# A change to a kernel

A Trainium2 kernel in Tile for eight cores. Each change is traced through the code before it is run; then its result is given, and at the end why.

## The inputs

From the reference program:

~~~python
kernel_name = 'mk_decoder_postln_d1_seqx_r4_f30bfd'
~~~

The reference program's inputs, by name, type and shape, before any split over the cores:

~~~text
x: bfloat16 [4, 512, 256]
ctx_1024: bfloat16 [4, 64, 256]
L0_attn_w_q: bfloat16 [256, 256]
L0_attn_w_k: bfloat16 [256, 256]
L0_attn_w_v: bfloat16 [256, 256]
L0_attn_w_o: bfloat16 [256, 256]
L0_xattn_wq: bfloat16 [256, 256]
L0_xattn_bq: bfloat16 [256]
L0_xattn_wk: bfloat16 [256, 256]
L0_xattn_bk: bfloat16 [256]
L0_xattn_wv: bfloat16 [256, 256]
L0_xattn_bv: bfloat16 [256]
L0_xattn_wo: bfloat16 [256, 256]
L0_xattn_bo: bfloat16 [256]
L0_ffn_router_w: bfloat16 [8, 256]
L0_ffn_w1: bfloat16 [8, 1024, 256]
L0_ffn_w2: bfloat16 [8, 256, 1024]
~~~

## The kernel

This version passes the check below. Lines that stand in the diff are not repeated here, as marked.

~~~python
import concourse.bass as bass
import concourse.tile as tile
from concourse import mybir
from concourse.masks import make_identity
BF = mybir.dt.bfloat16
F32 = mybir.dt.float32
I32 = mybir.dt.int32
ALU = mybir.AluOpType
ACT = mybir.ActivationFunctionType
AX = mybir.AxisListType
ET = mybir.EngineType
EIGHT = ("core_a", "core_b", "hbm")
FOUR = ("core_a", "core_b")
def input_shard_spec():
    return {
        "x": (FOUR, None, None),
        "ctx_1024": (FOUR, None, None),
        "L0_ffn_w1": (EIGHT, None, None),
        "L0_ffn_w2": (EIGHT, None, None),
    }
def kernel(tc, ins, outs):
    nc = tc.nc
# ... lines 23 to 29 stand in the diff
        def psS():
            return P.tile([128, 1024], F32, name="ps_s", tag="s", bufs=2)
# ... lines 32 to 38 stand in the diff
        xown = W.tile([128, 2, 256], BF, name="xown")
        sw = W.tile([128, 4, 2, 256], BF, name="sw")
        xw = W.tile([128, 4, 2, 256], BF, name="xw")
        w1n = W.tile([128, 8, 256], BF, name="w1n")
        w2n = W.tile([128, 2, 1024], BF, name="w2n")
        ctxn = W.tile([64, 256], BF, name="ctxn")
        rwn = W.tile([8, 256], BF, name="rwn")
        bqk = W.tile([128, 2, 2], BF, name="bqk")
        bv = W.tile([1, 256], BF, name="bv")
        bob = W.tile([128, 256], BF, name="bob")
        def ldw(eng, dst, i, n):
            eng.dma_start(out=dst[:, i], in_=ins[n].rearrange("(c p) d -> p c d", p=128))
        ldw(A, sw, 1, "L0_attn_w_k")
        ldw(A, sw, 0, "L0_attn_w_q")
        for i in range(2):
            nc.sync.dma_start(out=xin[:, 2 * i:2 * i + 2, :], in_=x[0, 256 * i:256 * i + 256, :].rearrange("(c p) d -> p c d", p=128))
        A.preload_act_table_set("natural_log_exp_and_others")
        A.dma_start(out=w1n[:], in_=ins["L0_ffn_w1"][0].rearrange("(c p) d -> p c d", p=128))
        nc.sync.dma_start(out=w2n[:], in_=ins["L0_ffn_w2"][0].rearrange("(c p) d -> p c d", p=128))
        ldw(nc.sync, sw, 2, "L0_attn_w_v")
        ldw(nc.sync, sw, 3, "L0_attn_w_o")
        nc.sync.dma_start(out=xown[:], in_=x[0, bass.ds(half * 256, 256), :].rearrange("(c p) d -> p c d", p=128))
        nc.sync.dma_start(out=ctxn[:], in_=ctx[0])
        for i, n in ((1, "k"), (2, "v"), (0, "q"), (3, "o")):
            nc.sync.dma_start(out=xw[:, i], in_=ins["L0_xattn_w" + n].rearrange("(c p) d -> p c d", p=128))
        for i, n in enumerate(("q", "k")):
            nc.sync.dma_start(out=bqk[:, i], in_=ins["L0_xattn_b" + n].rearrange("(c p) -> p c", p=128))
        nc.sync.dma_start(out=bv[:], in_=ins["L0_xattn_bv"].rearrange("(o d) -> o d", o=1))
        nc.sync.dma_start(out=bob[:], in_=ins["L0_xattn_bo"].rearrange("(o d) -> o d", o=1).to_broadcast([128, 256]))
        nc.sync.dma_start(out=rwn[:], in_=ins["L0_ffn_router_w"][:, :])
        junk = W.tile([128, 512], BF, name="junk")
        V.memset(junk[:], 0.0)
# ... lines 71 to 111 stand in the diff
        ones = W.tile([128, 128], BF, name="ones")
        G.memset(ones[:], 1.0)
        v2b = W.tile([128, 8, 2, 17], BF, name="v2b")
# ... lines 115 to 142 stand in the diff
        k2T = W.tile([128, 2, 64], BF, name="k2T")
        k2b = W.tile([128, 2, 8, 64], BF, name="k2b")
        bqf = W.tile([128, 2, 2], F32, name="bqf")
        x2 = W.tile([128, 2, 256], BF, name="x2")
# ... lines 147 to 153 stand in the diff
        rall = [W.tile([128, 8, 256], BF, name=f"rall{t}") for t in range(2)]
        def transposes(ps, srcs, w=128):
            for i, s in enumerate(srcs):
                p = s.shape[0]
                PE.transpose(ps[:s.shape[1], i * w:i * w + p], s, ident[:p, :p])
        def swtr(i, copy):
            ps = psM(BF)
            transposes(ps, [sw[:, i, t, c * 128:(c + 1) * 128] for c in range(2) for t in range(2)])
            copy(swT[:, i].rearrange("p c d -> p (c d)"), ps[:, 0:512])
        def xtr(i, copy):
# ... lines 164 to 207 stand in the diff
            r = rec[:, kind * 2 + t, h0:h0 + n]
            V.reciprocal(r, v[:, :, 16])
            V.tensor_tensor(a.rearrange("p (h d) -> p h d", d=16), v[:, :, 0:16], r.unsqueeze(2).to_broadcast([128, n, 16]), op=ALU.mult)
# ... lines 211 to 222 stand in the diff
                norm(po[:, 0:136], at[t][:, c * 128:(c + 1) * 128], t, 0, c * 8, 8)
        def avT(t, c):
            pt = psO(BF)
            transposes(pt, [at[t][:, c * 128:(c + 1) * 128]])
            V.tensor_copy(aT[t][:, c, :], pt[:, 0:128])
        def ln(src, resid, dst, on_act=False):
            r = S.tile([128, 256], F32, name="ln_r")
            V.tensor_tensor(r[:], src, resid, op=ALU.add)
            st = S.tile([128, 6], F32, name="ln_st")
            V.bn_stats(st[:], r[:])
            mv = S.tile([128, 2], F32, name="ln_mv")
            V.bn_aggr(mv[:], st[:])
            rs = S.tile([128, 1], F32, name="ln_rs")
            if on_act:
# ... lines 237 to 247 stand in the diff
            x1 = S.tile([128, 256], BF, name="x1")
            ln(ps[:, 0:256], xown[:, t, :], x1[:], t == 1)
            x1b = S.tile([128, 256], F32, name="x1b")
            G.tensor_tensor(x1b[:], x1[:], bob[:], op=ALU.add)
            yield
            pt = pool(BF)
            transposes(pt, [x1[:, 0:128], x1[:, 128:256]])
            x1T = S.tile([128, 2, 128], BF, name="x1T")
            V.tensor_copy(x1T[:].rearrange("p a b -> p (a b)"), pt[:, 0:256])
            yield
            pq = pool()
            for c in range(2):
                for k in range(2):
                    PE.matmul(pq[:, c * 128:c * 128 + 128], xw[:, 0, k, c * 128:(c + 1) * 128], x1T[:, k, :], start=k == 0, stop=k == 1)
            q2T = S.tile([128, 2, 128], BF, name="q2T")
            e2 = S.tile([128, 8, 128], BF, name="e2")
            for c in range(2):
                V.tensor_scalar(q2T[:, c, :], pq[:, c * 128:c * 128 + 128], bqf[:, 0, c:c + 1], None, op0=ALU.add)
            yield
            for c in range(2):
                px = pool()
                for j in range(4):
# ... lines 270 to 297 stand in the diff
            V.tensor_copy(lg[:], pr[:, 0:8])
            m8 = S.tile([128, 8], F32, name="m8")
            V.max(m8[:], lg[:])
# ... lines 301 to 377 stand in the diff
            V.tensor_copy(wown[j // 2][:, j % 2 * 1024:(j % 2 + 1) * 1024], ps[:])
        def xprep():
            ps = psM(BF)
            for c in range(2):
                PE.transpose(ps[:, c * 64:c * 64 + 64], ctxn[:, c * 128:(c + 1) * 128], ident[0:64, 0:64])
                PE.transpose(ps[:, 128 + c * 8:136 + c * 8], rwn[:, c * 128:(c + 1) * 128], ident[0:8, 0:8])
            V.tensor_copy(ctxT[:].rearrange("p a b -> p (a b)"), ps[:, 0:128])
            V.tensor_copy(rwT[:].rearrange("p a b -> p (a b)"), ps[:, 128:144])
            G.tensor_copy(bqf[:], bqk[:])
            yield
            ps = psM()
            for c in range(2):
                for k in range(2):
                    PE.matmul(ps[:, c * 64:c * 64 + 64], xw[:, 1, k, c * 128:(c + 1) * 128], ctxT[:, k, :], start=k == 0, stop=k == 1)
                V.tensor_scalar(k2T[:, c, :], ps[:, c * 64:c * 64 + 64], bqf[:, 1, c:c + 1], None, op0=ALU.add)
                G.tensor_tensor(k2b[:, c], k2T[:, c, :].unsqueeze(1).to_broadcast([128, 8, 64]), rowm[:].unsqueeze(2).to_broadcast([128, 8, 64]), op=ALU.mult)
            yield
            ps = psM()
            for r in range(2):
                o = ps[r * 64:r * 64 + 64, 0:256]
                for k in range(2):
                    PE.matmul(o, ctxT[:, k, :], xw[:, 2, k, :], start=k == 0, stop=False)
                PE.matmul(o, ones[0:1, 0:64], bv[:], start=False, stop=True)
                pv = o.rearrange("p (s r d) -> p s r d", s=8, r=2)
                V.tensor_copy(v2b[r * 64:r * 64 + 64, :, r, 0:16], pv[:, :, r, :])
            yield
        def vprep():
            swtr(2, V.tensor_copy)
            yield
            for g in range(2):
                ps = psM()
                for i in range(2):
                    kt = 2 * g + i
                    for k in range(2):
                        PE.matmul(ps[:, i * 256:i * 256 + 256], xT[:, k, kt * 128:(kt + 1) * 128], swT[:, 2, k, :], start=k == 0, stop=k == 1)
                V.tensor_copy(va[:, 2 * g:2 * g + 2, :, 0:16], ps[:].rearrange("p (t h d) -> p t h d", t=2, d=16))
                yield
        def bcast(i):
            with tc.collective(replica_groups=[list(range(8))], shared_outs=[wall[i][:]], sems=1, stream=f"w{i}") as cc:
                (recv,) = cc.sems
                inc = cc.remote_dma_broadcast_einops(wall[i][:], wown[i][:], remote_sem=recv, repeat="R p f -> S p R f")
                cc.wait_inc(recv, inc, acquire=[wall[i][:]])
        step = lambda g, n=1: [next(g, None) for _ in range(n)]
# ... lines 421 to 446 stand in the diff
                    flipw(i, w2s[i - 2])
                    if i == 3:
                        bcast(1)
# ... lines 450 to 556 stand in the diff
                cc.wait_inc(recv, inc, acquire=[rall[t][:]])
            nc.sync.dma_start(out=of[:, :, t, :], in_=rall[t][:])
~~~

## The check

Each version is built for the chip and then run in the instruction-level simulator with its race detector on. The run must end, and the outputs must be finite and agree with the reference within bounds. A version can fail by a data race, a semaphore race, a deadlock, NaN or inf, wrong values, a read of memory that it has not written, or a refusal by the build. The simulator fills memory that was never written with NaN and refuses most reads of bytes that still belong to an earlier tile. Tile gives a tile its slot at its first write; tiles of one tag take their slots in the order in which the code first writes them, while other ready work may be reordered; a deadlock over slots is found when the kernel is built.

## Change 1, to the kernel above

~~~diff
--- before.py
+++ after.py
@@ -23,7 +23,6 @@
     out = outs[0]
     x, ctx = ins["x"], ins["ctx_1024"]
     half = nc.sync.partition_id() % 2
-    qoff = (nc.tensor.partition_id() % 2) * 256
     V, A, G, PE = nc.vector, nc.scalar, nc.gpsimd, nc.tensor
     with tc.tile_pool(name="w", bufs=1) as W, tc.tile_pool(name="s", bufs=2) as S, tc.tile_pool(name="e", bufs=8) as E, \
             tc.tile_pool(name="h", bufs=6) as H, tc.tile_pool(name="p", bufs=1, space=bass.MemoryType.PSUM) as P:
@@ -32,7 +31,9 @@
         def psM(dt=F32):
             return P.tile([128, 512 if dt == F32 else 1024], dt, name="ps_m", tag="m", bufs=2)
         def psO(dt=F32):
-            return P.tile([128, 512 if dt == F32 else 1024], dt, name="ps_o", tag="o", bufs=2)
+            return P.tile([128, 512 if dt == F32 else 1024], dt, name="ps_o", tag="o", bufs=1)
+        def psA():
+            return P.tile([128, 512], F32, name="ps_a", tag="a", bufs=1)
         def psL(dt=F32):
             return P.tile([128, 1024 if dt == F32 else 2048], dt, name="ps_l", tag="s", bufs=2)
         xin = W.tile([128, 4, 256], BF, name="xin")
@@ -71,41 +72,26 @@
         def warm(ps, n, lhsT, rhs):
             for _ in range(n):
                 PE.matmul(ps, lhsT, rhs, start=True, stop=True)
-        warm(psS()[:, 0:512], 8, junk[:, 0:128], junk[:])
+        ident = W.tile([128, 128], BF, name="ident")
+        make_identity(nc, ident[:])
         pi = W.tile([128, 1], I32, name="pi")
         G.iota(pi[:], pattern=[[0, 1]], base=0, channel_multiplier=1)
-        ident = W.tile([128, 128], BF, name="ident")
-        make_identity(nc, ident[:])
-        cg = W.tile([128, 8, 16], F32, name="cg")
-        G.iota(cg[:], pattern=[[1, 8], [0, 16]], base=0, channel_multiplier=0, allow_small_or_imprecise_dtypes=True)
+        cg = W.tile([128, 8], F32, name="cg")
+        G.iota(cg[:], pattern=[[1, 8]], base=0, channel_multiplier=0, allow_small_or_imprecise_dtypes=True)
         pg = W.tile([128, 1], I32, name="pg")
         V.tensor_scalar(pg[:], pi[:], 4, None, op0=ALU.logical_shift_right)
-        pgx = W.tile([128, 1], I32, name="pgx")
-        V.tensor_scalar(pgx[:], pg[:], 1, None, op0=ALU.bitwise_xor)
-        pb = W.tile([128, 1], I32, name="pb")
-        V.tensor_scalar(pb[:], pg[:], 1, None, op0=ALU.bitwise_and)
-        pgf = W.tile([128, 2], F32, name="pgf")
-        V.tensor_copy(pgf[:, 0:1], pg[:])
-        V.tensor_copy(pgf[:, 1:2], pgx[:])
-        msk = W.tile([128, 2], F32, name="msk")
-        V.tensor_copy(msk[:, 1:2], pb[:])
-        V.tensor_scalar(msk[:, 0:1], pb[:], -1.0, 1.0, op0=ALU.mult, op1=ALU.add)
-        omsk = W.tile([128, 2], F32, name="omsk")
-        V.tensor_scalar(omsk[:], msk[:], -0.0625, 0.0625, op0=ALU.mult, op1=ALU.add)
-        mhalf = W.tile([128, 2], F32, name="mhalf")
-        V.tensor_scalar(mhalf[:], msk[:], -0.5, None, op0=ALU.mult)
-        bswm = W.tile([128, 2, 128], BF, name="bswm")
-        cgf = cg[:].rearrange("p a b -> p (a b)")
-        for par in range(2):
-            V.tensor_scalar(bswm[:, par, :], cgf, pgf[:, 1:2], mhalf[:, par:par + 1], op0=ALU.is_equal, op1=ALU.mult)
-        rowm = W.tile([128, 8], BF, name="rowm")
-        V.tensor_scalar(rowm[:], cg[:, :, 0], pgf[:, 0:1], None, op0=ALU.is_equal)
+        pgf = W.tile([128, 1], F32, name="pgf")
+        V.tensor_copy(pgf[:], pg[:])
+        rowm = W.tile([128, 8], F32, name="rowm")
+        V.tensor_scalar(rowm[:], cg[:], pgf[:], None, op0=ALU.is_equal)
+        shift = W.tile([128, 1], F32, name="shift")
+        G.memset(shift[:], -76.0)
         nhalf = W.tile([128, 1], F32, name="nhalf")
         G.memset(nhalf[:], -0.5)
         epst = W.tile([128, 1], F32, name="epst")
         G.memset(epst[:], 1e-5)
-        kc = W.tile([1, 6], I32, name="kc")
-        for i, v in enumerate((1, 128, 2, 8, 4, 256)):
+        kc = W.tile([1, 4], I32, name="kc")
+        for i, v in enumerate((1, 128, 2, 8)):
             G.memset(kc[:, i:i + 1], v)
         va = W.tile([128, 4, 16, 17], BF, name="va")
         G.memset(va[:, :, :, 16:17], 1.0)
@@ -115,28 +101,25 @@
         G.memset(v2b[:], 0.0)
         G.memset(v2b[0:64, :, 0, 16:17], 1.0)
         G.memset(v2b[64:128, :, 1, 16:17], 1.0)
+        ebase = W.tile([128, 8], F32, name="ebase")
+        G.memset(ebase[:], 2.718281828459045)
         tri = W.tile([128, 128], F32, name="tri")
         G.iota(tri[:], pattern=[[1, 128]], base=0, channel_multiplier=-1, allow_small_or_imprecise_dtypes=True)
         ups = W.tile([128, 128], BF, name="ups")
-        V.tensor_scalar(ups[:], tri[:], 0.0, None, op0=ALU.is_gt)
+        G.tensor_scalar(ups[:], tri[:], 0.0, None, op0=ALU.is_gt)
         iof = W.tile([128, 128], F32, name="iof")
         G.iota(iof[:], pattern=[[1, 128]], base=1, channel_multiplier=0, allow_small_or_imprecise_dtypes=True)
         io1 = W.tile([128, 128], BF, name="io1")
-        V.tensor_copy(io1[:], iof[:])
-        NY = 3
-        yS = [W.tile([128, 4, 128], BF, name=f"yS{i}") for i in range(NY)]
+        G.tensor_copy(io1[:], iof[:])
+        NY, NH = 3, 3
+        yS = [W.tile([128, 2, 128], BF, name=f"yS{i}") for i in range(NY)]
         for i in range(NY):
             G.memset(yS[i][:], 0.0)
         xT = W.tile([128, 2, 512], BF, name="xT")
         swT = W.tile([128, 4, 2, 256], BF, name="swT")
-        kT = W.tile([128, 2, 2, 512], BF, name="kT")
-        qT = W.tile([128, 2, 2, 256], BF, name="qT")
-        qz = W.tile([128, 2, 2, 4, 256], BF, name="qz")
-        V.memset(qz[:, 0].rearrange("p a b c -> p (a b c)"), 0.0)
-        G.memset(qz[:, 1].rearrange("p a b c -> p (a b c)"), 0.0)
-        aq = W.tile([128, 2, 256], BF, name="aq")
+        kT = W.tile([128, 2, 512], BF, name="kT")
         qs = W.tile([128, 2, 256], BF, name="qs")
-        blk = W.tile([128, 2, 2, 128], BF, name="blk")
+        qz = W.tile([128, 2, 8, 256], BF, name="qz")
         rec = W.tile([128, 4, 16], F32, name="rec")
         ctxT = W.tile([128, 2, 64], BF, name="ctxT")
         rwT = W.tile([128, 2, 8], BF, name="rwT")
@@ -147,7 +130,7 @@
         Pm = W.tile([128, 2, 8, 128], BF, name="Pm")
         ws = W.tile([128, 2, 8], F32, name="ws")
         GT = W.tile([128, 2, 8, 128], BF, name="GT")
-        xg = W.tile([128, 8, 2, 2, 128], BF, name="xg")
+        xg = W.tile([128, 2, 8, 2, 128], BF, name="xg")
         wown = [W.tile([128, 2048], BF, name=f"wown{i}") for i in range(2)]
         wall = [W.tile([128, 8, 2048], BF, name=f"wall{i}") for i in range(2)]
         res = W.tile([128, 2, 256], BF, name="res")
@@ -164,44 +147,32 @@
             ps = psL(BF)
             transposes(ps, [xin[:, 2 * i + t, c * 128:(c + 1) * 128] for c in range(2) for t in range(2)])
             copy(xT[:, :, i * 256:i * 256 + 256], ps[:, 0:512].rearrange("p (c q) -> p c q", c=2))
-        pks, pqs = {}, {}
+        pqs = {}
         def qproj(c):
             pqs[c] = pq = psO()
             for k in range(2):
                 PE.matmul(pq[:, 0:256], swT[:, 0, k, c * 128:(c + 1) * 128], xT[:, k, bass.ds(qoff, 256)], start=k == 0, stop=k == 1)
-            A.activation(aq[:, c, :], pq[:, 0:256], ACT.Abs)
-            A.copy(qs[:, c, :], pq[:, 0:256])
+            if c == 0:
+                for h in range(2):
+                    V.tensor_scalar(qz[:, c, h, :], pq[:, 0:256], rowm[:, h:h + 1], None, op0=ALU.mult)
+            V.tensor_copy(qs[:, c, :], pq[:, 0:256])
+            for h in range(2 - 2 * c, 8):
+                V.tensor_scalar(qz[:, c, h, :], qs[:, c, :], rowm[:, h:h + 1], None, op0=ALU.mult)
         def kproj(c):
-            pks[c] = pk = psM()
+            pk = psM()
             for k in range(2):
                 PE.matmul(pk[:], swT[:, 1, k, c * 128:(c + 1) * 128], xT[:, k, :], start=k == 0, stop=k == 1)
-            km = S.tile([128, 1], F32, name="km")
-            V.tensor_reduce(km[:], pk[:], axis=AX.X, op=ALU.max, apply_absolute_value=True)
-            V.tensor_scalar(blk[:, c].rearrange("p a b -> p (a b)"), bswm[:].rearrange("p a b -> p (a b)"), km[:], None, op0=ALU.mult)
-            A.activation(kT[:, c, 0, :], pk[:], ACT.Identity, bias=omsk[:, 0:1], scale=msk[:, 0:1])
-            if c == 0:
-                A.activation(kT[:, c, 1, :], pk[:], ACT.Identity, bias=omsk[:, 1:2], scale=msk[:, 1:2])
-            else:
-                V.tensor_scalar(kT[:, c, 1, :], pk[:], msk[:, 1:2], omsk[:, 1:2], op0=ALU.mult, op1=ALU.add)
-        def qshift(c):
-            pb = psL()
-            for par in range(2):
-                PE.matmul(pb[:, par * 256:par * 256 + 256], blk[:, c, par, :], aq[:, c, :], start=True, stop=True)
-            for par in range(2):
-                V.scalar_tensor_tensor(qT[:, c, par, :], qs[:, c, :], msk[:, par:par + 1], pb[:, par * 256:par * 256 + 256], op0=ALU.mult, op1=ALU.add)
-                for j in range(4):
-                    r = slice(32 * j, 32 * j + 32)
-                    (G if c == 1 and j % 2 else V).tensor_copy(qz[r, c, par, j, :], qT[r, c, par, :])
+            (V.tensor_copy if c else A.copy)(kT[:, c, :], pk[:])
         es = {}
         pos_ = {}
         def scores(i):
-            t, c, par, jj = i >> 3, (i >> 2) & 1, (i >> 1) & 1, i & 1
+            t, c, hh = i >> 3, (i >> 2) & 1, i & 3
             ps = psS()
             for kt in range(4):
-                PE.matmul(ps[:, kt * 256:kt * 256 + 256].rearrange("p (j q) -> p j q", j=2), kT[:, c, par, kt * 128:(kt + 1) * 128],
-                          qz[:, c, par, 2 * jj:2 * jj + 2, t * 128:(t + 1) * 128], start=True, stop=True)
+                PE.matmul(ps[:, kt * 256:kt * 256 + 256].rearrange("p (j q) -> p j q", j=2), kT[:, c, kt * 128:(kt + 1) * 128],
+                          qz[:, c, 2 * hh:2 * hh + 2, t * 128:(t + 1) * 128], start=True, stop=True)
             e = E.tile([128, 4, 2, 128], BF, name="e")
-            A.activation(e[:].rearrange("p a b c -> p (a b c)"), ps[:], ACT.Exp, scale=0.25)
+            A.activation(e[:].rearrange("p a b c -> p (a b c)"), ps[:], ACT.Exp, scale=0.25, bias=shift[:])
             es[i] = e
         def norm(po, a, t, kind, h0, n):
             v = po.rearrange("p (h d) -> p h d", d=17)
@@ -211,12 +182,12 @@
         at = [S.tile([128, 256], BF, name="at") for _ in range(2)]
         aT = [S.tile([128, 2, 128], BF, name="aT") for _ in range(2)]
         def av(i):
-            t, c, par, jj = i >> 3, (i >> 2) & 1, (i >> 1) & 1, i & 1
+            t, c, hh = i >> 3, (i >> 2) & 1, i & 3
             if i % 4 == 0:
-                pos_[t, c] = psO()
+                pos_[t, c] = psA()
             po = pos_[t, c]
             for j2 in range(2):
-                h = 4 * jj + 2 * j2 + par
+                h = 2 * hh + j2
                 for kt in range(4):
                     PE.matmul(po[:, h * 17:h * 17 + 17], es[i][:, kt, j2, :], va[:, kt, c * 8 + h, :], start=kt == 0, stop=kt == 3)
             if i % 4 == 3:
@@ -237,11 +208,12 @@
                 A.activation(rs[:], mv[:, 1:2], ACT.Ln, bias=epst[:])
                 A.activation(rs[:], rs[:], ACT.Exp, scale=-0.5)
             else:
-                G.tensor_scalar(rs[:], mv[:, 1:2], 1e-5, None, op0=ALU.add)
+                V.tensor_scalar(rs[:], mv[:, 1:2], 1e-5, None, op0=ALU.add)
                 G.tensor_tensor(rs[:], rs[:], nhalf[:], op=ALU.pow)
             V.tensor_scalar(dst, r[:], mv[:, 0:1], rs[:], op0=ALU.subtract, op1=ALU.mult)
         def chain(t):
             pool = psL if t else psM
+            late = psO if t else psM
             ps = pool()
             for k in range(2):
                 PE.matmul(ps[:, 0:256], aT[t][:, k, :], swT[:, 3, k, :], start=k == 0, stop=k == 1)
@@ -270,28 +242,28 @@
                     PE.matmul(px[:, j * 128:j * 128 + 128], k2b[:, c, 2 * j:2 * j + 2, :].rearrange("p a b -> p (a b)"), q2T[:, c, :], start=True, stop=True)
                 A.activation(e2[:, c * 4:c * 4 + 4, :].rearrange("p a b -> p (a b)"), px[:, 0:512], ACT.Exp, scale=0.25)
             yield
-            po = pool()
+            po = late()
             for cj in range(8):
                 PE.matmul(po[:, cj * 34:cj * 34 + 34], e2[:, cj, :], v2b[:, cj].rearrange("p a b -> p (a b)"), start=True, stop=True)
             a2 = S.tile([128, 256], BF, name="a2")
             norm(po[:, 0:272], a2[:], t, 1, 0, 16)
             yield
-            pt = pool(BF)
+            pt = late(BF)
             transposes(pt, [a2[:, 0:128], a2[:, 128:256]])
             a2T = S.tile([128, 2, 128], BF, name="a2T")
             V.tensor_copy(a2T[:].rearrange("p a b -> p (a b)"), pt[:, 0:256])
             yield
-            ps = pool()
+            ps = late()
             for k in range(2):
                 PE.matmul(ps[:, 0:256], a2T[:, k, :], xw[:, 3, k, :], start=k == 0, stop=k == 1)
-            ln(ps[:, 0:256], x1b[:], x2[:, t, :], t == 1)
-            yield
-            pt = pool(BF)
+            ln(ps[:, 0:256], x1b[:], x2[:, t, :])
+            yield
+            pt = late(BF)
             transposes(pt, [x2[:, t, 0:128], x2[:, t, 128:256]])
             x2T = S.tile([128, 2, 128], BF, name="x2T")
             V.tensor_copy(x2T[:].rearrange("p a b -> p (a b)"), pt[:, 0:256])
             yield
-            pr = pool()
+            pr = late()
             for k in range(2):
                 PE.matmul(pr[:, 0:8], x2T[:, k, :], rwT[:, k, :], start=k == 0, stop=k == 1)
             lg = S.tile([128, 8], F32, name="lg")
@@ -301,77 +273,53 @@
             cnt = S.tile([128, 8], BF, name="cnt")
             V.tensor_scalar(cnt[:], lg[:], m8[:, 1:2], None, op0=ALU.is_ge)
             yield
-            pc = pool()
+            pc = late()
             PE.matmul(pc[:, 0:8], ups[:], cnt[:], start=True, stop=True)
             PE.matmul(pc[:, 8:16], ones[:], cnt[:], start=True, stop=True)
+            V.tensor_scalar(nreg[t][:], pc[0:1, 8:16], 1.0, None, op0=ALU.max)
             pos = S.tile([128, 8], F32, name="pos")
-            if t == 0:
-                V.tensor_scalar(c0[:], pc[0:1, 8:16], 1.0, None, op0=ALU.max)
-            else:
-                V.tensor_tensor(nreg[:], pc[0:1, 8:16], c0[:], op=ALU.max)
-                shapes()
             V.scalar_tensor_tensor(pos[:], pc[:, 0:8], 1.0, cnt[:], op0=ALU.add, op1=ALU.mult)
-            nm = S.tile([128, 1], F32, name="nm")
+            shapes(t)
+            yield
+            for e in range(8):
+                V.tensor_scalar(Pm[:, t, e, :], io1[:], pos[:, e:e + 1], None, op0=ALU.is_equal)
+                pd = psM()
+                for k in range(2):
+                    PE.matmul(pd[:, k * 128:k * 128 + 128].shape_from_register(SR[t, ET.PE][e]), x2[:, t, k * 128:(k + 1) * 128],
+                              Pm[:, t, e, :].shape_from_register(SR[t, ET.PE][e]), start=k == 0, stop=True, skip_group_check=True)
+                V.tensor_copy(xg[:, t, e, :, :].shape_from_register(SR[t, ET.DVE][e]), pd[:, 0:256].rearrange("p (k s) -> p k s", k=2).shape_from_register(SR[t, ET.DVE][e]))
+                yield
             pe = S.tile([128, 8], F32, name="pe")
             zs = S.tile([128, 1], F32, name="zs")
-            yield
-            if t == 0:
-                V.tensor_scalar(nm[:], m8[:, 0:1], -1.0, None, op0=ALU.mult)
-                A.activation(pe[:], lg[:], ACT.Exp, bias=nm[:], accum_out=zs[:])
-                for q in range(2):
-                    for e in range(4 * q, 4 * q + 4):
-                        V.tensor_scalar(Pm[:, t, e, :], io1[:], pos[:, e:e + 1], None, op0=ALU.is_equal)
-                    for k in range(2):
-                        pd = pool()
-                        PE.matmul(pd[:, 0:512], x2[:, t, k * 128:(k + 1) * 128], Pm[:, t, 4 * q:4 * q + 4, :].rearrange("p a b -> p (a b)"), start=True, stop=True)
-                        A.copy(xg[:, 4 * q:4 * q + 4, k, t, :], pd[:, 0:512].rearrange("p (e s) -> p e s", e=4))
-            else:
-                for e in range(8):
-                    V.tensor_scalar(Pm[:, t, e, :], io1[:], pos[:, e:e + 1], None, op0=ALU.is_equal)
-                    if e == 0:
-                        V.tensor_scalar(nm[:], m8[:, 0:1], -1.0, None, op0=ALU.mult)
-                        A.activation(pe[:], lg[:], ACT.Exp, bias=nm[:], accum_out=zs[:])
-                        A.activation(zj[:], zs[:], ACT.Gelu)
-                    pd = psM()
-                    for k in range(2):
-                        PE.matmul(pd[:, k * 256:k * 256 + 128].shape_from_register(SR1[ET.PE][e]), x2[:, t, k * 128:(k + 1) * 128],
-                                  Pm[:, t, e, :].shape_from_register(SR1[ET.PE][e]), start=True, stop=True)
-                    V.tensor_copy(xg[:, e, :, t, :].shape_from_register(SR1[ET.DVE][e]), pd[:].rearrange("p (k s) -> p k s", k=2)[:, :, 0:128].shape_from_register(SR1[ET.DVE][e]))
-                    if e % 2:
-                        yield
-            if t == 0:
-                yield
+            V.tensor_scalar(pe[:], lg[:], m8[:, 0:1], None, op0=ALU.subtract)
+            G.tensor_tensor(pe[:], ebase[:], pe[:], op=ALU.pow)
+            V.tensor_reduce(zs[:], pe[:], axis=AX.X, op=ALU.add)
             V.reciprocal(zs[:], zs[:])
             wr = S.tile([128, 8], BF, name="wr")
             V.tensor_scalar(wr[:], pe[:], zs[:], None, op0=ALU.mult)
-            gpool = psO if t else psM
-            pw = gpool()
+            pw = psO()
             for e in range(8):
                 PE.matmul(pw[:, e:e + 1], Pm[:, t, e, :], wr[:, e:e + 1], start=True, stop=True)
             V.tensor_copy(ws[:, t, :], pw[:, 0:8])
-            pt = gpool(BF)
+            yield
+            pt = psO(BF)
             transposes(pt, [Pm[:, t, e, :] for e in range(8)])
-            (V.tensor_copy if t else A.copy)(GT[:, t].rearrange("p a b -> p (a b)"), pt[:, 0:1024])
-        SR, SR1 = {}, {}
-        zj = W.tile([128, 1], F32, name="zj")
-        def shapes():
+            V.tensor_copy(GT[:, t].rearrange("p a b -> p (a b)"), pt[:, 0:1024])
+            yield
+        SR = {}
+        def shapes(t):
             why = "a tile has 128 tokens"
-            for et, eng, d in ((ET.PE, PE, 2), (ET.Activation, A, 3), (ET.DVE, V, 4)):
-                one, big, dim = KC[et][0], KC[et][1], KC[et][d]
-                _, ns = nc.values_load_multi_w_load_instructions(nreg[0:1, :], engines=[et], min_val=0, max_val=128, skip_runtime_bounds_check_because=why)
-                SR[et] = [eng.shape_register(e) for e in range(8)]
+            for et, eng, d in ((ET.DVE, V, 2), (ET.PE, PE, 0), (ET.Activation, A, 3)):
+                one, big, dim = KC[et][0], KC[et][0 if et == ET.PE else 1], KC[et][d]
+                _, ns = nc.values_load_multi_w_load_instructions(nreg[t][0:1, :], engines=[et], min_val=0, max_val=128, skip_runtime_bounds_check_because=why)
+                SR[t, et] = [eng.shape_register(8 * t + e) for e in range(8)]
                 for g in range(2):
-                    eng.move_shape(SR[et][g * 4:g * 4 + 4], [[(one, ns[g * 4 + i]), (big, dim), (one, one), (one, one)] for i in range(4)])
-                if et != ET.Activation:
-                    st2, n2 = (one, one) if et == ET.PE else (KC[et][5], KC[et][2])
-                    SR1[et] = [eng.shape_register(8 + e) for e in range(8)]
-                    for g in range(2):
-                        eng.move_shape(SR1[et][g * 4:g * 4 + 4], [[(one, ns[g * 4 + i]), (st2, n2), (one, one), (one, one)] for i in range(4)])
+                    eng.move_shape(SR[t, et][g * 4:g * 4 + 4], [[(one, ns[g * 4 + i]), (big, dim), (one, one), (one, one)] for i in range(4)])
         KC = {}
-        for et in (ET.PE, ET.Activation, ET.DVE):
-            KC[et] = nc.values_load_multi_w_load_instructions(kc[0:1, :], engines=[et], min_val=1, max_val=256, skip_runtime_bounds_check_because="constants")[1]
-        c0 = W.tile([1, 8], F32, name="c0")
-        nreg = W.tile([1, 8], I32, name="nreg")
+        def consts():
+            for et in (ET.PE, ET.Activation, ET.DVE):
+                KC[et] = nc.values_load_multi_w_load_instructions(kc[0:1, :], engines=[et], min_val=1, max_val=256, skip_runtime_bounds_check_because="constants")[1]
+        nreg = [W.tile([1, 8], I32, name=f"nreg{t}") for t in range(2)]
         def flipw(j, src):
             ps = psO(BF)
             transposes(ps, src)
@@ -421,26 +369,76 @@
         w1s = [[w1n[:, t, j * 128:(j + 1) * 128] for t in range(8)] for j in range(2)]
         w2s = [[w2n[:, c, h * 128:(h + 1) * 128] for h in range(j * 4, j * 4 + 4) for c in range(2)] for j in range(2)]
         vp, xp, ch = vprep(), xprep(), [chain(0), chain(1)]
-        fill = lambda n: warm(psO()[:, 0:128], n, junk[:, 0:128], junk[:, 0:128])
+        fill = lambda n: warm(psM()[:, 0:128], n, junk[:, 0:128], junk[:, 0:128])
+        w1T = wall[0][:].rearrange("p e (k h) -> p e k h", k=2)
+        w2T = wall[1][:].rearrange("p e (h d) -> p e h d", h=8)
+        hTs = [W.tile([128, 8, 128], BF, name=f"hT{i}") for i in range(NH)]
+        pys, yvs = {}, {}
+        acc = None
+        def up(u):
+            t, e = u >> 3, u & 7
+            rp, ra = SR[t, ET.PE][e], SR[t, ET.Activation][e]
+            ph = psS()
+            phv = ph[:].rearrange("p (i s) -> p i s", i=8)
+            for hc in range(8):
+                for k in range(2):
+                    PE.matmul(phv[:, hc].shape_from_register(rp), w1T[:, e, k, hc * 128:hc * 128 + 128], xg[:, t, e, k].shape_from_register(rp), start=k == 0, stop=k == 1)
+            A.activation(hTs[u % NH][:].shape_from_register(ra), phv.shape_from_register(ra), ACT.Gelu)
+        def down(u):
+            t, e = u >> 3, u & 7
+            rp, rv = SR[t, ET.PE][e], SR[t, ET.DVE][e]
+            py = psM()
+            pyv = py[:, 0:256].rearrange("p (c s) -> p c s", c=2)
+            for hc in range(8):
+                for c in range(2):
+                    PE.matmul(pyv[:, c].shape_from_register(rp), w2T[:, e, hc, c * 128:c * 128 + 128], hTs[u % NH][:, hc].shape_from_register(rp),
+                              start=(hc == 0 and c == 0), stop=hc == 7, skip_group_check=True)
+            V.tensor_copy(yS[u % NY][:].shape_from_register(rv), pyv.shape_from_register(rv))
+        def flip(u):
+            t, e = u >> 3, u & 7
+            pt = psM(BF)
+            transposes(pt, [yS[u % NY][:, c, :] for c in range(2)])
+            yv = S.tile([128, 256], BF, name="yv", bufs=3)
+            V.tensor_scalar(yv[:], pt[:, 0:256], ws[:, t, e:e + 1], None, op0=ALU.mult)
+            yvs[u] = yv
+        def resid(t):
+            PE.matmul(acc[:, t * 256:t * 256 + 256], ident[:], x2[:, t, :], start=t == 0, stop=False, skip_group_check=True)
+        def comb(u):
+            t, e = u >> 3, u & 7
+            PE.matmul(acc[:, t * 256:t * 256 + 256], GT[:, t, e, :], yvs[u][:], start=False, stop=e == 7, skip_group_check=True)
+        def final(t, on_act):
+            st = S.tile([128, 6], F32, name="ln_st")
+            V.bn_stats(st[:], acc[:, t * 256:t * 256 + 256])
+            mv = S.tile([128, 2], F32, name="ln_mv")
+            V.bn_aggr(mv[:], st[:])
+            rs = S.tile([128, 1], F32, name="ln_rs")
+            if on_act:
+                A.activation(rs[:], mv[:, 1:2], ACT.Ln, bias=epst[:])
+                A.activation(rs[:], rs[:], ACT.Exp, scale=-0.5)
+            else:
+                V.tensor_scalar(rs[:], mv[:, 1:2], 1e-5, None, op0=ALU.add)
+                G.tensor_tensor(rs[:], rs[:], nhalf[:], op=ALU.pow)
+            V.tensor_scalar(res[:, t, :], acc[:, t * 256:t * 256 + 256], mv[:, 0:1], rs[:], op0=ALU.subtract, op1=ALU.mult)
         with tc.manual_schedule(engines={ET.PE}):
+            qoff = (nc.tensor.partition_id() % 2) * 256
+            warm(psS()[:, 0:512], 6, junk[:, 0:128], junk[:])
+            consts()
             swtr(1, V.tensor_copy)
             xtr(0, A.copy)
             xtr(1, V.tensor_copy)
             swtr(0, V.tensor_copy)
+            kproj(0)
             qproj(0)
-            kproj(0)
-            qproj(1)
-            qshift(0)
             scores(0)
-            flipw(0, w1s[0])
             scores(1)
             kproj(1)
+            qproj(1)
+            flipw(0, w1s[0])
             flipw(1, w1s[1])
             bcast(0)
-            for i in range(18):
+            for i in range(16):
                 if i == 0:
-                    qshift(1)
-                    step(vp)
+                    step(vp, 2)
                 elif i == 1:
                     step(vp, 2)
                 elif i in (2, 3):
@@ -450,107 +448,52 @@
                 elif i == 4:
                     swtr(3, V.tensor_copy)
                     step(xp)
+                elif i == 5:
+                    step(xp)
                 elif i == 6:
-                    step(xp)
-                elif i == 7:
                     avT(0, 0)
                     step(xp)
-                elif i == 11:
+                elif i == 10:
                     avT(0, 1)
-                elif i == 12:
-                    step(ch[0])
-                elif i == 15:
-                    step(ch[0])
-                    avT(1, 0)
-                elif i == 16:
-                    step(ch[0])
-                elif i == 17:
+                elif i >= 11:
                     step(ch[0])
                 if i + 2 < 16:
                     scores(i + 2)
                 if i >= 2:
                     av(i - 2)
-            order = ["T", (0, 1), (1, 1), (0, 1), (0, 1), 4, (1, 1), (1, 1), (1, 1), (0, 1), (0, 1), (1, 1), (0, 1), (1, 1), (1, 1), (0, 1),
-                     8, (1, 1), 2, (1, 1), 3, (1, 1), 3]
-            for o in order:
-                if o == "T":
-                    avT(1, 1)
-                elif isinstance(o, int):
-                    fill(o)
-                else:
-                    step(ch[o[0]], o[1])
-        w1T = wall[0][:].rearrange("p e (k h) -> p e k h", k=2)
-        w2T = wall[1][:].rearrange("p e (h d) -> p e h d", h=8)
-        hts, pys = {}, {}
-        def up(e, hq):
-            rp, ra = SR[ET.PE][e], SR[ET.Activation][e]
-            ph = psS()
-            phv = ph[:].rearrange("p (i t s) -> p i t s", i=4, t=2)
-            for i in range(4):
-                hc = hq * 4 + i
-                for k in range(2):
-                    PE.matmul(phv[:, i].shape_from_register(rp), w1T[:, e, k, hc * 128:hc * 128 + 128], xg[:, e, k].shape_from_register(rp), start=k == 0, stop=k == 1)
-            hT = H.tile([128, 8, 128], BF, name="hT")
-            A.activation(hT[:].shape_from_register(ra), ph[:].rearrange("p (a s) -> p a s", s=128).shape_from_register(ra), ACT.Gelu)
-            hts[e, hq] = hT
-        def down(e, hq):
-            rp = SR[ET.PE][e]
-            if hq == 0:
-                pys[e] = psM()
-            pyv = pys[e][:].rearrange("p (c t s) -> p c t s", c=2, t=2)
-            for i in range(4):
-                hc = hq * 4 + i
-                for c in range(2):
-                    PE.matmul(pyv[:, c].shape_from_register(rp), w2T[:, e, hc, c * 128:c * 128 + 128], hts[e, hq][:, 2 * i:2 * i + 2, :].shape_from_register(rp),
-                              start=(hc == 0 and c == 0), stop=hc == 7, skip_group_check=True)
-            if hq == 1:
-                ys = yS[e % NY]
-                V.tensor_copy(ys[:].shape_from_register(SR[ET.DVE][e]), pys[e][:].rearrange("p (a s) -> p a s", s=128).shape_from_register(SR[ET.DVE][e]))
-        yvs = {}
-        def flip(e):
-            pt = psO(BF)
-            transposes(pt, [yS[e % NY][:, c * 2 + t, :] for t in range(2) for c in range(2)])
-            yv = S.tile([128, 2, 256], BF, name="yv")
-            for t in range(2):
-                V.tensor_scalar(yv[:, t, :], pt[:, t * 256:t * 256 + 256], ws[:, t, e:e + 1], None, op0=ALU.mult)
-            yvs[e] = yv
-        def comb(e):
-            for t in range(2):
-                PE.matmul(acc[:, t * 256:t * 256 + 256], GT[:, t, e, :], yvs[e][:, t, :], start=False, stop=e == 7, skip_group_check=True)
-        with tc.manual_schedule(engines={ET.PE}):
-            for q in range(4):
-                step(ch[1])
-                up(q // 2, q % 2)
-            step(ch[0])
-            step(ch[1])
-            acc = psO()
-            for t in range(2):
-                PE.matmul(acc[:, t * 256:t * 256 + 256], ident[:], x2[:, t, :], start=t == 0, stop=False, skip_group_check=True)
-            for e in range(8):
-                down(e, 0)
-                if e > 0:
-                    flip(e - 1)
-                if e < 6:
-                    up(e + 2, 0)
-                down(e, 1)
-                if e > 0:
-                    comb(e - 1)
-                if e < 6:
-                    up(e + 2, 1)
-            flip(7)
-            comb(7)
+                if i == 14:
+                    avT(1, 0)
+                    av(13)
+            av(14)
+            av(15)
+            avT(1, 1)
+            for c, n in ((1, 1), (0, 1), (1, 1), (0, 1), (1, 1), (0, 1), (0, 1), (1, 1), (0, 8), (0, 2)):
+                step(ch[c], n)
+        with tc.manual_schedule(engines={ET.PE, ET.Activation}):
+            acc = psA()
+            for u in range(-2, 18):
+                if u == -2:
+                    A.preload_act_table_set("gelu_and_others")
+                step(ch[1], {0: 1, 1: 1, 2: 1, 3: 1, 4: 1, 5: 1, 6: 2, 7: 3, 8: 3, 9: 1, 10: 1}.get(u, 0))
+                if u + 2 < 16:
+                    up(u + 2)
+                if u == 1:
+                    resid(0)
+                if u == 8:
+                    resid(1)
+                if 0 <= u < 16:
+                    down(u)
+                if 0 <= u - 1 < 16:
+                    flip(u - 1)
+                if 0 <= u - 2 < 16:
+                    comb(u - 2)
+                if u == 9:
+                    final(0, False)
+                if u == 15:
+                    A.preload_act_table_set("natural_log_exp_and_others")
+            final(1, True)
         of = out.rearrange("b s d -> (b s) d").rearrange("(r t p) d -> p r t d", r=8, t=2)
-        A.activation(zj[:], zj[:], ACT.Exp)
-        mv = S.tile([128, 2, 2], F32, name="mv3")
-        rs = S.tile([128, 2], F32, name="rs3")
         for t in range(2):
-            st = S.tile([128, 6], F32, name="ln_st")
-            V.bn_stats(st[:], acc[:, t * 256:t * 256 + 256])
-            V.bn_aggr(mv[:, t, :], st[:])
-            A.activation(rs[:, t:t + 1], mv[:, t, 1:2], ACT.Ln, bias=epst[:])
-            A.activation(rs[:, t:t + 1], rs[:, t:t + 1], ACT.Exp, scale=-0.5)
-        for t in range(2):
-            V.tensor_scalar(res[:, t, :], acc[:, t * 256:t * 256 + 256], mv[:, t, 0:1], rs[:, t:t + 1], op0=ALU.subtract, op1=ALU.mult)
             with tc.collective(replica_groups=[list(range(8))], shared_outs=[rall[t][:]], sems=1, stream=f"r{t}") as cc:
                 (recv,) = cc.sems
                 inc = cc.remote_dma_broadcast_einops(rall[t][:], res[:, t, :], remote_sem=recv, repeat="R p f -> S p R f")
~~~

### Trace

1. Hunks in order.
- `qoff` moves into the first scheduled block. Tag "o" drops to one buffer; `psA` (tag "a", one buffer) is new.
- Constants: `cg`, `pgf`, `rowm` reshaped, `shift` and `ebase` added, `kc` cut to four, the mask tiles removed.
- `yS` is `[128,2,128]`, `kT` loses its parity dim, `qz` is `[128,2,8,256]`, and `xg` becomes `[128,2,8,2,128]`.
- `qproj`, `kproj`, `scores`, `av` rewritten; `qshift` removed.
- `ln`: the epsilon add goes to V.
- `chain` gets `late`, one yield per expert, and a separate yield before and after `GT`.
- `shapes(t)`, `nreg[t]`, `consts()`.
- `up/down/flip/comb` work per unit `u`, `resid/final` per `t`, and the driver loops are rewritten.

2. PSUM space. Tag "s" is 4 KiB times 2, which is four banks. Tag "m" is two, "o" one, "a" one. That makes eight banks, the number the Trainium skill gives for PSUM, so the space fits.

3. Can the single "o" slot deadlock? Users are `qproj`, `flipw`, `avT`, the `late` tiles of chain 1, and `pw` and `pt` of both chains. Each is written and evacuated inside one generator segment, for example `V.tensor_copy(ws[:, t, :], pw[:, 0:8])` before the `yield`. None stays live while the other chain takes the slot. No cycle appears.

4. Tag "a". `pos_[t, c] = psA()` runs at i = 0, 4, 8, 12. Each is read by `norm` at i%4==3, and `acc = psA()` comes after `av(15)`. Its first write is `resid(0)` at u=1. The slot passes in order.

5. `av(13)` appears twice: at loop i=14 explicitly, and at i=15 through `av(i - 2)`. Does the repeat corrupt `pos_[1,1]`? Heads 2 and 3 (columns 34 to 67) restart with `start=kt==0` and rewrite the same sums. Heads 0 and 1 keep their data, since the first matmul clears only bits. `es[13]` is among the last eight `e` tiles, so its slot is not reused. `norm` comes at `av(15)`. This is waste only.

6. New score path. For c=0, h=0,1 are written from `pq`, and h=2..7 by `range(2 - 2*c, 8)`. For c=1 the range is 0..7. All eight `qz` slices of each c are written before `scores` needs them: `qproj(0)` before `scores(0)`, and `qproj(1)` before the `scores(4)` of trip i=2. Whether the constant shift of -76 suits the data depends on the drawn inputs; the printed lines do not settle it.

7. Shape registers. PE gets `(one, n),(one, one)`; DVE gets `(one, n),(128, 2)`; ACT gets `(one, n),(128, 8)`. These match `pyv[:, c]`, `yS` `[128,2,128]`, and `hT` `[128,8,128]`. Indices `8*t+e` reach 15, as `8 + e` did on PE and DVE. Columns past n of `yS` are zero or finite, from the memset or an older unit.

8. Accumulation flags. In `down` only hc=0, c=0 starts; c=1 finds cleared bits and overwrites. `resid(0)` clears the `acc` bank, so `resid(1)` at u=8 overwrites columns 256 to 511. The Trainium skill's PSUM page gives this idiom for groups on disjoint columns. `pd` with k=1 and no start follows the same rule.

9. Generator counts. The segments of `chain` ended by a `yield` are: (1) x1, (2) x1T, (3) q2T, (4) e2, (5) a2, (6) a2T, (7) x2, (8) x2T, (9) lg/cnt, (10) pc and `shapes(t)`, (11 to 18) one per expert, (19) `wr`, `pw`, `ws`, (20) `pt` and `GT`. The k-th `next` runs segment k, so twenty calls are needed for `GT` to be written.

10. Calls on `ch[1]`. In the first block the list holds (1,1) four times: 4. In the second, u=0..5 give 6, u=6 gives 2, u=7 and u=8 give 3 each, u=9 and u=10 one each: 16. The total is 20. Registers for t=1 come at u=5, expert 0 at u=6 before `up(8)`, and `GT[:, 1]` at u=10 before `comb(8)`. Chain 1 closes exactly.

11. Calls on `ch[0]`. `elif i >= 11: step(ch[0])` in `range(16)` runs for i = 11, 12, 13, 14, 15: 5 calls. The list `(1, 1), (0, 1), (1, 1), (0, 1), (1, 1), (0, 1), (0, 1), (1, 1), (0, 8), (0, 2)` holds (0,1) four times, then 8 and 2: 14 calls. The total is 19. The second block steps only `ch[1]`.

12. Is the count method sound? Applied to the old code, chain 0 has 11 yields, hence 12 segments. Its calls were i=12, 15, 16, 17 (4), seven `(0, 1)` in `order`, and one `step(ch[0])` in the second block: 12. It matches, so the numbering is confirmed.

13. Could another line run segment 20 of chain 0? `(0, 8)` covers segments 10 to 17, and `(0, 2)` covers 18 and 19. The trip i=10 takes `avT(0, 1)`, and i=4..6 step only `xp`. Nothing else advances it. `GT[:, t]` is written solely by `V.tensor_copy(GT[:, t].rearrange(...), pt[:, 0:1024])`, and no memset touches `GT`. Therefore `GT[:, 0]` is never written.

14. Consumer. At u=2, `comb(0)` issues `PE.matmul(acc[:, 0:256], GT[:, 0, 0, :], yvs[0][:], ...)`. That reads unwritten SBUF as the stationary operand. `GT[:, 1]` is first written at u=10, later in the code and in a different half. All of `comb(0)` to `comb(7)` read the missing half. If the read were let through, NaN would spread into `acc` and `res`.

15. Remaining places. `vp` needs 3 calls and gets 4; `xp` needs 3 and gets i=4, 5, 6. `final(0)` at u=9 follows `comb(7)`, and `comb(8)` at u=10 shares its bank under Tile's ordering. `rowm` in F32 as a per-partition scalar is legal.

16. Weighing. The missing twentieth step of chain 0 is certain on every schedule, and is met at the first `comb`. The repeated `av(13)` is harmless. The forecast is a refused read of never-written `GT[:, 0]`; NaN in the output would be the later sign of the same fault.

Verdict before the run: it reads memory that it has not written, or goes out of bounds (chance of passing: 3 in 100).

### Result

The version read memory that it had not written, or went out of bounds.

~~~text
concourse.bass_interp.WorkerFailure: Worker process crashed during simulation: 1 (exit code 1), 2 (exit code 1), 3 (exit code 1), 4 (exit code 1), 6 (exit code 1), 7 (exit code 1), 8 (exit code 1)
Worker 1 raised RuntimeError: Attempt to read data for sbuf tensor GT_208 (id: 53) accessed memory that's uninitialized
(The other workers' errors are in this exception's `raised`, and on stderr.)
~~~

## Trying a fix

Steps 11, 13 and 14 found this fault. Worker 1's tensor `GT_208` is the `GT` tile whose `t=0` half needs chain 0's twentieth segment; only 19 calls are made. The repair must supply one more call before the second block's `comb(0)`, so `(0, 2)` becomes `(0, 3)`.

~~~diff
--- before.py
+++ after.py
@@ -468,5 +468,5 @@
             av(15)
             avT(1, 1)
-            for c, n in ((1, 1), (0, 1), (1, 1), (0, 1), (1, 1), (0, 1), (0, 1), (1, 1), (0, 8), (0, 2)):
+            for c, n in ((1, 1), (0, 1), (1, 1), (0, 1), (1, 1), (0, 1), (0, 1), (1, 1), (0, 8), (0, 3)):
                 step(ch[c], n)
         with tc.manual_schedule(engines={ET.PE, ET.Activation}):
~~~

Chain 0 now gets 5 + 15 = 20 calls, so its transposes and the copy into `GT[:, 0]` run before any `comb`. The copy ends the use of the single "o" slot in that same segment, and no space is added. Chain 1 already has 20 calls. What remains is a fault hidden behind the early stop, chiefly whether the constant shift of -76 suits the drawn scores; a pass is likely. Chance of passing: 88 in 100.

The patched version passed the check.

The pass confirms that one more call on chain 0 was missing; it says nothing of the hunks singly, and the patched version was not run on a chip. The patch cures the fault: `(0, 3)` runs the copy into `GT[:, 0]`. It gives up no part of the change and adds no waits beyond that segment's own. A `step(ch[0])` in the second block before `comb(0)` at u=2 would be another place to mend; it was not tried.

## Why change 1 failed

The rule is generator arithmetic, taken from the code: a segment runs only when its own `next` is made, and `next(g, None)` leaves an unfinished generator without complaint. Before the change, chain 0 had as many calls as segments.

A chip would be harmed too (not run): by the code, the first 128 tokens of each core would be combined with whatever bytes SBUF held.

The trace in hindsight. Steps 9, 11 and 13 decided it and hold: the segment count, the call count and the sole writer of `GT[:, 0]`. Step 12 tested the method on the passing kernel, 4 + 7 + 1 = 12 calls for 12 segments. Step 10's 4 + 16 = 20 for chain 1 also holds. Step 1 has a slip that changes nothing here: `rowm` is not reshaped, it stays `[128, 8]` and goes from BF to F32.

The message names no half of `GT`; the patched version adds only a call on chain 0 and passes, which settles that `GT[:, 0]` was the half left unwritten. That the first reader is `comb(0)` stays likely. Step 6 left the fixed shift of -76 open; the patched version passes with the same shift on the drawn inputs, and with the repeated `av(13)` of step 5.

To carry over. When a change adds or moves yields in a generator that is advanced by hand, or alters the calls that advance it, recount the segments against every `step` call for each instance, and check that the call running the last write comes before its reader.
